# Gated FFN, rotary causal multi-head attention, second gated FFN, with residuals

A Trainium2 kernel in raw Bass, and a series of changes to it. Each change is traced through the code, then its result is given.

The first block runs a gated FFN and the rotary projections over 8 chunks of 512 tokens, and keeps queries, keys and values in DRAM scratch. The second block takes attention in 16 quads of four heads, through three buffer sets of `qst`, `kst` and `vq`. A first pass of 52 steps per quad, 48 score pieces and 4 turns, runs a quad ahead: PE fills PSUM banks 3 to 5, Vector reduces row maxima, and `score_ready` and `max_ready` count the steps. SP copies the negated maxima into the query rows, PE forms `keyed` scores from them, Scalar takes exponentials, Pool masks them, and PE multiplies by the values. The last block normalises, projects and runs a second gated FFN; counting semaphores order the engines throughout.

## The inputs

The reference program's inputs, by name, type and shape:

~~~text
L0_attn_x: float32 [4, 1024, 256]
L0_attn_Wq: float32 [256, 256]
L0_attn_bq: float32 [256]
L0_attn_Wk: float32 [256, 256]
L0_attn_bk: float32 [256]
L0_attn_Wv: float32 [256, 256]
L0_attn_bv: float32 [256]
L0_attn_Wo: float32 [256, 256]
L0_attn_bo: float32 [256]
L0_ffn_W1: float32 [1024, 256]
L0_ffn_W2: float32 [256, 1024]
L0_ffn_W3: float32 [1024, 256]
~~~

## The kernel

This version passes the check below. Parts that the changes do not touch are left out, as marked.

~~~python
from contextlib import ExitStack
import numpy as np
import concourse.bass as bass
from concourse import mybir
F32 = mybir.dt.float32
F32R = mybir.dt.float32r
I32 = mybir.dt.int32
ALU = mybir.AluOpType
ACT = mybir.ActivationFunctionType
AX = mybir.AxisListType
P = 128
B, S, D = 4, 1024, 256
HID = 1024
NH = 16
DH = D // NH
TOK = B * S
CH = 512
NC = TOK // CH
TPC = CH // P
KD = D // P
NHT = HID // P
EPS = 1e-5
QUADS = B * NH // 4
NB = S // P
NEG = -1e38
SCALE = float(DH) ** -0.5
def later(value):
    return not isinstance(value, int) or value > 0
def build_program(nc, x, w1t, w3t, w2t, wqkvo, bqk, bvo, cos_t, sin_t, hadamard, identity, causal, out):
    with ExitStack() as ctx:
        def sb(name, shape, dt=F32, scope=ctx):
            return scope.enter_context(nc.sbuf_tensor(name, shape, dt))
        def sem(name):
            return ctx.enter_context(nc.semaphore(name))
        dve_passed, pool_passed = sem("dve_passed"), sem("pool_passed")
        qk_d = nc.dram_tensor("qk_scratch", [2, 2, NC, D, CH], F32, kind="Internal").ap()
        v_d = nc.dram_tensor("v_scratch", [TOK, NH * 32], F32, kind="Internal").ap()
        x1_d = nc.dram_tensor("x1_scratch", [TOK, D], F32, kind="Internal").ap()
        att_d = nc.dram_tensor("att_scratch", [NC, D, CH], F32, kind="Internal").ap()
        rec_d = nc.dram_tensor("rec_scratch", [QUADS, 4, S], F32, kind="Internal").ap()
        head_d = nc.dram_tensor("head_scratch", [2, 2, S], F32, kind="Internal").ap()
# ... lines 42 to 54 left out
        ps = ctx.enter_context(nc.psum_tensor("ps", [P, 8, CH], F32))
        GATE, LIN, YB, TB = (0, 1), (2, 3), 4, 6
# ... lines 57 to 60 left out
        gate_ready, lin_ready, silu_ready, hid_ready = sem("gate_ready"), sem("lin_ready"), sem("silu_ready"), sem("hid_ready")
        hh_ready, hl_ready, y_ready, xo_ready, xo_stored = (
            sem("hh_ready"), sem("hl_ready"), sem("y_ready"), sem("xo_ready"), sem("xo_stored"))
        class Buffers:
            pass
# ... lines 66 to 95 left out
        def ln_rstd(pool, f, n, seed_done, newton_done, rstd_done):
            pool.wait_ge(seed_done, 3 * n + 3)
            done = 11 * n
            for step in range(3):
                last = step == 2
                if step:
                    pool.wait_ge(newton_done, done)
                pool.tensor_tensor(f.newt[:], f.rstd[:], f.rstd[:], ALU.mult).then_inc(newton_done, 1)
                pool.wait_ge(newton_done, done + 1)
                pool.tensor_tensor(f.newt[:], f.newt[:], f.veps[:], ALU.mult).then_inc(newton_done, 1)
                pool.wait_ge(newton_done, done + 2)
                pool.sem_inc(pool_passed)
                pool.tensor_scalar(f.newt[:], f.newt[:], -0.5, 1.5, ALU.mult, ALU.add).then_inc(newton_done, 1)
                pool.wait_ge(newton_done, done + 3)
                pool.tensor_tensor(f.rstd[:], f.rstd[:], f.newt[:], ALU.mult).then_inc(rstd_done if last else newton_done, 1)
                done = done + 4
        def ln_scale(dve, dst, src, f, n, rstd_done, done):
# ... lines 113 to 122 left out
        def pe_up(pe, f, n, hts, banks_free=None):
            for ht in hts:
                g, r = n * NHT + ht, ht % 2
                if ht == 0:
                    pe.wait_ge(xh_ready, KD * n + KD)
                    pe.wait_ge(xl_ready, KD * n + KD)
                    if banks_free is not None and later(banks_free[1]):
                        pe.wait_ge(*banks_free)
                for w_h, w_l, bank, freed, done in ((w1_h, w1_l, GATE[r], silu_ready, gate_ready),
# ... lines 132 to 140 left out
        def pe_down(pe, f, n, tiles):
            for j in tiles:
                dst = ps[:, YB + j // 2, (j % 2) * D:(j % 2 + 1) * D]
                if j % 2 == 0 and later(2 * n - 1 + j // 2):
                    pe.wait_ge(xo_ready, 2 * n - 1 + j // 2)
                for ht in range(NHT):
                    if j == 0:
# ... lines 148 to 164 left out
        def act_hidden_high(act, f, n, ht):
            g, r = n * NHT + ht, ht % 2
            act.wait_ge(hid_ready, g + 1)
            if ht == 0 and later(TPC * n):
                act.wait_ge(y_ready, TPC * n)
            act.activation(f.hh[:, ht, :], f.hid[:, r, :], ACT.Identity).then_inc(hh_ready, 1)
# ... lines 171 to 190 left out
        def dve_residual(dve, f, n, stored):
            for b in range(2):
# ... lines 193 to 197 left out
                dve.tensor_tensor(f.xo[:, 2 * b:2 * b + 2, :], ps[:, YB + b, :].rearrange("p (j d) -> p j d", d=D),
                                  f.xres[:, 2 * b:2 * b + 2, :], ALU.add).then_inc(xo_ready, 1)
        def dve_keep_residual(dve, f, n):
            if later(2 * n):
                dve.wait_ge(xo_ready, 2 * n)
            dve.tensor_copy(f.xres[:], f.xin[:]).then_inc(xres_ready, 1)
        def pool_hidden_low(pool, f, n, hts):
            for ht in hts:
                g, r = n * NHT + ht, ht % 2
                pool.wait_ge(hh_ready, g + 1)
                pool.tensor_tensor(f.hl[:, ht, :], f.hid[:, r, :], f.hh[:, ht, :].bitcast(F32), ALU.subtract)\
                    .then_inc(hl_ready, 1)
        def rows(dram, c):
            return dram[bass.ts(c, CH), :].rearrange("(j p) d -> p j d", p=P)
# ... lines 212 to 228 left out
        NPJ = 2 * KD
        PIECE_BANK = (GATE[0], LIN[0], GATE[1], LIN[1])
# ... lines 231 to 243 left out
                had_raw, had = sb("had_raw", [P, P], F32, weights), sb("had", [P, P], F32R, weights)
            vaug = sb("vaug", [P, TPC, NH, 32], F32, scope)
            x1n = sb("x1n", [P, TPC, D], F32, scope)
            x1h, x1l = sb("x1h", [P, KD, CH], F32R, scope), sb("x1l", [P, KD, CH], F32R, scope)
            qb = sb("qb", [P, 2, CH], F32, scope)
            swap = sb("swap", [P, 2, CH], F32, scope)
            qcos = sb("qcos", [P, 2, CH], F32, scope)
            rope = sb("rope", [P, 2, CH], F32, scope)
            rope_h, rope_l = sb("rope_h", [P, NPJ, CH], F32R, scope), sb("rope_l", [P, NPJ, CH], F32R, scope)
        q_loaded = [sem(f"q_loaded{a}") for a in range(3)]
        k_loaded = [sem(f"k_loaded{a}") for a in range(3)]
        vq_loaded = [sem(f"vq_loaded{a}") for a in range(3)]
        causal_loaded = sem("causal_loaded")
        clear_ready, ones_made, head_rows_stored = sem("clear_ready"), sem("ones_made"), sem("head_rows_stored")
        CLEARED = (0, 1, 2)
        score_ready, max_ready, row_max_ready = sem("score_ready"), sem("max_ready"), sem("row_max_ready")
        negmax_loaded = [sem(f"negmax_loaded{r}") for r in range(2)]
        keyed_ready, prob_ready, masked_ready = sem("keyed_ready"), sem("prob_ready"), sem("masked_ready")
        pv_ready, att_ready, att_stored = sem("pv_ready"), sem("att_ready"), sem("att_stored")
        sums_loaded, rec_ready, rec_stored = sem("sums_loaded"), sem("rec_ready"), sem("rec_stored")
        KEYED, SCORE, ATT = 0, 3, 6
        STEPS = 4 * NB
        PIECES = []
        for i in range(NB):
            w = P * (i + 1)
            if w <= CH:
                PIECES.append((i, 0, w, max(w, 256), True))
            else:
                first = 384 if w == 640 else CH
                PIECES.append((i, 0, first, first, False))
                PIECES.append((i, first, w - first, max(w - first, 256), True))
        NP = len(PIECES)
        PER_HEAD = NP + 1
        ORDER = []
        for h in range(4):
            for k in range(NP):
                ORDER.append(("piece", h, k))
                if h and k == 2:
                    ORDER.append(("turn", h - 1, 0))
        ORDER.append(("turn", 3, 0))
        NO = len(ORDER)
        SHARE = (8, 8, 7, 7, 7, 6, 6, 3)
        STEP_PIECES = [(2 if S - (k // 4) * P > CH else 1) for k in range(STEPS)]
        PIECE_AT = [sum(STEP_PIECES[:k]) for k in range(STEPS + 1)]
        NK = PIECE_AT[STEPS]
        TURN_AT = [ORDER.index(("turn", h, 0)) for h in range(4)]
        qst, kst, vq = [None] * 3, [None] * 3, [None] * 3
        with ExitStack() as scope:
            def queries(a):
                qst[a] = [sb(f"qst{a}{g}", [P, S], F32R, scope) for g in range(2)]
            def keys(a):
                kst[a] = [sb(f"kst{a}{h}", [P, S], F32R, scope) for h in range(4)]
            def value_rows(a):
                vq[a] = sb(f"vq{a}", [P, NB, 4, 32], F32, scope)
            queries(1), keys(1), value_rows(1), value_rows(2)
            queries(0), keys(0), value_rows(0)
# ... lines 300 to 303 left out
        with ExitStack() as scope:
# ... lines 305 to 314 left out
            def load_attention(sp, c):
                b, half = c // 2, c % 2
                if later(c):
                    sp.wait_ge(al_ready, KD * c)
                for k in range(KD):
                    sp.dma_start(attn[:, k, :], att_d[c, k * P:(k + 1) * P, :]).then_inc(att_loaded, 16)
                    sp.dma_start(inv[:, k, :],
                                 rec_d[bass.ds(4 * b + 2 * k, 2), :, bass.ts(half, CH)].rearrange("q h t -> (q h) t")
                                 .unsqueeze(1).broadcast_to([8, DH, CH])).then_inc(rec_loaded, 16)
            def project_attention(pe, c, bank=TB):
                pe.wait_ge(ah_ready, KD * c + KD)
                pe.wait_ge(al_ready, KD * c + KD)
                for j in range(TPC):
                    dst, cols = ps[:, bank + j // 2, (j % 2) * D:(j % 2 + 1) * D], slice(j * P, (j + 1) * P)
                    for k in range(KD):
                        pe.matmul(dst, ah[:, k, cols], wp_h[:, 3, k, :], start=(k == 0), stop=False)
                        pe.matmul(dst, ah[:, k, cols], wp_l[:, 3, k, :], start=False, stop=False)
                        ins = pe.matmul(dst, al[:, k, cols], wp_h[:, 3, k, :], start=False, stop=(k == KD - 1))
                    ins.then_inc(wo_ready, 1)
# ... lines 334 to 336 left out
            def act_split(act, c):
                for k in range(KD):
                    act.wait_ge(norm_ready, KD * c + k + 1)
                    if k == 0 and later(TPC * c):
                        act.wait_ge(wo_ready, TPC * c)
                    act.activation(ah[:, k, :], attn[:, k, :], ACT.Identity).then_inc(ah_ready, 1)
            def normalise(dve, c):
                dve.wait_ge(att_loaded, 16 * KD * (c + 1))
                dve.wait_ge(rec_loaded, 16 * KD * (c + 1))
                for k in range(KD):
                    dve.tensor_tensor(attn[:, k, :], attn[:, k, :], inv[:, k, :], ALU.mult).then_inc(norm_ready, 1)
            def attention_out(dve, c, bank=TB):
                for j in range(TPC):
                    dve.wait_ge(wo_ready, TPC * c + (j // 2) * 2 + 2)
                    dve.wait_ge(bias_ready, TPC * c + j + 1)
                    dve.tensor_tensor(f3.xin[:, j, :], ps[:, bank + j // 2, (j % 2) * D:(j % 2 + 1) * D],
                                      f3.xin[:, j, :], ALU.add).then_inc(x2_ready, 1)
                dve.wait_ge(x2_ready, TPC * c + TPC)
                ln_stats(dve, f3.xin, f3, NC + c, stats_ready, var_ready, seed_ready)
# ... lines 356 to 362 left out
                        .then_inc(al_ready, 1)
            def add_bias(pool, c):
                pool.wait_ge(xin_loaded, 16 * (NC + c + 1))
                for j in range(TPC):
                    pool.tensor_tensor(f3.xin[:, j, :], f3.xin[:, j, :], bvo_s[:, 1, :], ALU.add).then_inc(bias_ready, 1)
            def store_rec(sp, q):
                sp.wait_ge(rec_ready, q + 1)
                sp.dma_start(rec_d[q, :, :].rearrange("h (p n) -> (h p) n", n=32), rec[:])\
                  .then_inc(rec_stored, 16)
            def reciprocal(dve, q):
                dve.wait_ge(sums_loaded, 16 * 8 * (q + 1))
                if later(q):
                    dve.wait_ge(rec_stored, 16 * q)
                dve.reciprocal(rec[:], sums[:]).then_inc(rec_ready, 1)
            def clear_keys(pool, a):
                for h in range(4):
                    if 4 * (CLEARED.index(a)) + h:
                        pool.wait_ge(clear_ready, 4 * CLEARED.index(a) + h)
                    pool.memset(kst[a][h][:].bitcast(F32), 0.0).then_inc(clear_ready, 1)
            def load_head_rows(sp, a):
                if a == CLEARED[0]:
                    sp.wait_ge(head_rows_stored, 16 * 4)
                sp.wait_ge(clear_ready, 4 * (CLEARED.index(a) + 1))
                for h in range(4):
                    sp.dma_start(kst[a][h][96:98, :].bitcast(F32), head_d[h % 2]).then_inc(k_loaded[a], 16)
            def load_quad(sp, q, a):
                b, u = q // 4, q % 4
                if later(q - 2):
                    sp.wait_ge(pv_ready, NB * (q - 2))
                for part, row in ((0, 0), (1, 32), (0, 64)):
                    for g in range(2):
                        sp.dma_start(qst[a][g][row:row + 32, :].bitcast(F32).rearrange("r (u t) -> r u t", u=2),
                                     qk_d[part, 0, bass.ds(2 * b, 2), bass.ds(64 * u + 32 * g, 32), :]
                                     .rearrange("u r t -> r u t")).then_inc(q_loaded[a], 16)
                for part, row in ((0, 0), (0, 32), (1, 64)):
                    for h in range(4):
                        r = row + DH * (h % 2)
                        sp.dma_start(kst[a][h][r:r + DH, :].bitcast(F32).rearrange("r (u t) -> r u t", u=2),
                                     qk_d[part, 1, bass.ds(2 * b, 2), bass.ds(64 * u + DH * h, DH), :]
                                     .rearrange("u r t -> r u t")).then_inc(k_loaded[a], 16)
                sp.dma_start(vq[a][:].rearrange("p n h d -> p n (h d)"),
                             v_d[bass.ts(b, S), bass.ts(u, P)].rearrange("(n p) f -> p n f", p=P))\
                  .then_inc(vq_loaded[a], 16)
            def load_negmax(sp, q, a):
                for h in range(4):
                    sp.wait_ge(max_ready, NO * q + TURN_AT[h] + 1)
                    sp.dma_start(qst[a][h // 2][96 + h % 2:97 + h % 2, :].bitcast(F32),
                                 negmax[:, h % 2, :].bitcast(F32)).then_inc(negmax_loaded[h % 2], 16)
            def pe_first_pass(pe, q, a, j, n):
                kind, h, k = ORDER[n]
                s, bank = NO * q + n, SCORE + (NO * a + n) % 3
                if n == 0:
                    pe.wait_ge(q_loaded[a], 16 * 6 * (j + 1))
                    pe.wait_ge(k_loaded[a], 16 * (12 * (j + 1) + 4))
                if later(s - 2):
                    pe.wait_ge(max_ready, s - 2)
                if kind == "piece":
                    i, t0, _, cols, _ = PIECES[k]
                    pe.matmul(ps[:, bank, 0:cols], qst[a][h // 2][0:96, i * P:(i + 1) * P],
                              kst[a][h][0:96, t0:t0 + cols], start=True, stop=True).then_inc(score_ready, 1)
                else:
                    pe.wait_ge(row_max_ready, 4 * q + h + 1)
                    pe.transpose(ps[0:NB, bank, 0:P], part_max[:, h % 2, 0:NB], ident[:]).then_inc(score_ready, 1)
            def dve_first_pass(dve, q, a, n):
                kind, h, k = ORDER[n]
                ring = (NO * a + n) % 3
                s, bank, m = NO * q + n, SCORE + ring, part_max[:, h % 2, :]
                dve.wait_ge(score_ready, s + 1)
                if kind == "turn":
# ... lines 432 to 447 left out
            with nc.Block() as block:
                @block.sync
                def _(sp):
# ... lines 451 to 460 left out
                    def store_projections(c):
                        for j in range(NPJ):
                            m = NPJ * c + j
                            which, e = j // KD, j % KD
                            sp.wait_ge(rope_h_ready, m + 1)
                            sp.dma_start(qk_d[0, which, c, e * P:(e + 1) * P, :], rope_h[:, j, :].bitcast(F32))\
                              .then_inc(rope_h_stored[j], 16)
                            sp.wait_ge(rope_l_ready, m + 1)
                            sp.dma_start(qk_d[1, which, c, e * P:(e + 1) * P, :], rope_l[:, j, :].bitcast(F32))\
                              .then_inc(rope_l_stored[j], 16)
                        sp.wait_ge(v_kept, TPC * c + TPC)
                        sp.dma_start(rows(v_d, c), vaug[:].rearrange("p j h d -> p j (h d)")).then_inc(v_stored, 16)
                    def store_x1(c):
                        sp.wait_ge(xo_ready, 2 * c + 2)
                        sp.dma_start(rows(x1_d, c), f1.xo[:]).then_inc(xo_stored, 16)
                    load_x(0)
# ... lines 477 to 492 left out
                    def steady(c):
                        load_x(c + 1)
                        load_tables(c - 1)
                        store_projections(c - 1)
                        store_x1(c)
                    steady(1)
                    with sp.Fori(2, NC - 1) as c:
                        steady(c)
                    load_tables(NC - 2)
                    store_projections(NC - 2)
                    store_x1(NC - 1)
                    load_tables(NC - 1)
                    for j in range(NPJ):
                        sp.wait_ge(rope_h_stored[j], 16 * (NC - 1))
                        sp.wait_ge(rope_l_stored[j], 16 * (NC - 1))
                    sp.wait_ge(v_stored, 16 * (NC - 1))
                    for a in range(2):
                        load_head_rows(sp, a)
                        load_quad(sp, a, a)
                    store_projections(NC - 1)
                    load_negmax(sp, 0, 0)
                    for j in range(NPJ):
                        sp.wait_ge(rope_h_stored[j], 16 * NC)
                        sp.wait_ge(rope_l_stored[j], 16 * NC)
                    sp.wait_ge(v_stored, 16 * NC)
                    sp.wait_ge(xo_stored, 16 * NC)
                @block.tensor
                def _(pe):
                    def transpose_x(c):
                        pe.wait_ge(xn_ready, c + 1)
                        if later(TPC * (c - 1)):
                            pe.wait_ge(v_kept, TPC * (c - 1))
                        pe_transpose(pe, f1.xn, xT_ready)
                    def transpose_x1(c):
                        pe.wait_ge(x1n_ready, c + 1)
                        pe_transpose(pe, x1n, x1T_ready)
# ... lines 529 to 570 left out
                    def steady(c):
                        pe_up(pe, f1, c, range(6), banks_free=(qb_ready, NPJ * (c - 1)))
                        transpose_x1(c - 1)
                        pe_up(pe, f1, c, (6, 7))
                        project(c - 1, NHT * c + NHT, NHT * c + NHT)
# ... lines 576 to 579 left out
                    pe.wait_ge(wp_h_ready, 1)
                    pe.wait_ge(wp_l_ready, 1)
                    steady(1)
                    down(1)
                    with pe.Fori(2, NC - 1) as c:
                        steady(c)
                        down(c)
                    steady(NC - 1)
                    pe_down(pe, f1, NC - 1, range(TPC))
                    pe.wait_ge(v_kept, TPC * (NC - 1))
                    transpose_x1(NC - 1)
                    pe.wait_ge(qb_ready, NPJ * (NC - 1))
                    project(NC - 1, NHT * NC, NHT * NC)
                    pe.wait_ge(qb_ready, NPJ * NC)
                    for n in range(NO):
                        pe_first_pass(pe, 0, 0, 0, n)
                @block.scalar
                def _(act):
                    def biased(c, j):
                        m, r = NPJ * c + j, j % 2
                        act.wait_ge(proj_ready, m + 1)
                        if later(m - 1):
                            act.wait_ge(swap_ready, m - 1)
                            act.wait_ge(cos_ready, m - 1)
                        act.activation(qb[:, r, :], ps[:, PIECE_BANK[j], :], ACT.Identity,
                                       bias=bqk_s[:, j // KD, j % KD:j % KD + 1]).then_inc(qb_ready, 1)
                    def rope_high(c, j):
                        m, r = NPJ * c + j, j % 2
                        act.wait_ge(rope_ready, m + 1)
# ... lines 609 to 611 left out
                    def projections(c):
                        biased(c, 0)
                        for j in range(1, NPJ):
                            biased(c, j)
                            rope_high(c, j - 1)
                        rope_high(c, NPJ - 1)
# ... lines 618 to 635 left out
                    def steady(c):
                        act_up(act, f1, c, range(6))
                        act_x_high(act, x1h, c - 1, x1T_ready, x1h_ready)
                        act_up(act, f1, c, (6, 7))
                        projections(c - 1)
# ... lines 641 to 649 left out
                def _(dve):
# ... lines 651 to 657 left out
                    def norm_mid(c):
                        dve.wait_ge(xo_ready, 2 * c + 2)
                        ln_stats(dve, f1.xo, mid, c, mid_stats, mid_var, mid_seed)
                    def scale_mid(c):
# ... lines 662 to 682 left out
                    def projections(c):
                        swap_rows(c, 0)
                        for j in range(1, NPJ):
                            swap_rows(c, j)
                            rotate(c, j - 1)
                        rotate(c, NPJ - 1)
                        for j in range(TPC):
                            dve.wait_ge(v_ready, TPC * c + (j // 2) * 2 + 2)
                            if j == 0 and later(16 * c):
                                dve.wait_ge(v_stored, 16 * c)
                            dve.tensor_tensor(vaug[:, j, :, 0:DH],
                                              ps[:, TB + j // 2, (j % 2) * D:(j % 2 + 1) * D].rearrange("p (h d) -> p h d", d=DH),
                                              bvo_s[:, 0, :].rearrange("p (h d) -> p h d", d=DH), ALU.add).then_inc(v_kept, 1)
# ... lines 696 to 739 left out
                    norm_mid(0)
                    def steady(c, last):
                        dve_hidden(dve, f1, c, range(2))
                        scale_mid(c - 1)
                        dve_hidden(dve, f1, c, (2,))
                        if not last:
                            norm_in(c + 1)
                        dve_hidden(dve, f1, c, (3,))
                        if not last:
                            scale_in(c + 1)
                        dve_hidden(dve, f1, c, (4, 5))
                        dve_x_low(dve, x1l, x1h, c - 1, x1h_ready, x1l_ready)
                        dve_hidden(dve, f1, c, (6, 7))
                        projections(c - 1)
                        if not last:
                            dve_x_low(dve, f1.xl, f1.xh, c + 1, xh_ready, xl_ready)
                        dve_residual(dve, f1, c, 16 * c)
                        if not last:
                            dve_keep_residual(dve, f1, c + 1)
                        norm_mid(c)
                    steady(1, False)
                    with dve.Fori(2, NC - 1) as c:
                        steady(c, False)
                    steady(NC - 1, True)
                    scale_mid(NC - 1)
                    dve_x_low(dve, x1l, x1h, NC - 1, x1h_ready, x1l_ready)
                    projections(NC - 1)
                    dve.wait_ge(causal_loaded, 16)
                    dve.wait_ge(head_rows_stored, 16 * 4)
                    for n in range(NO):
                        dve_first_pass(dve, 0, 0, n)
                @block.gpsimd
                def _(pool):
                    def times_cos(c, j):
                        m, r = NPJ * c + j, j % 2
                        if j == 0:
                            pool.wait_ge(table_loaded, 32 * c + 32)
                        pool.wait_ge(qb_ready, m + 1)
                        if later(m - 1):
                            pool.wait_ge(rope_ready, m - 1)
                        pool.tensor_tensor(qcos[:, r, :], qb[:, r, :], cos_s[:], ALU.mult).then_inc(cos_ready, 1)
                    def rope_low(c, j):
                        m, r = NPJ * c + j, j % 2
                        pool.wait_ge(rope_h_ready, m + 1)
# ... lines 784 to 787 left out
                    def projections(c):
                        times_cos(c, 0)
                        for j in range(1, NPJ):
                            times_cos(c, j)
                            rope_low(c, j - 1)
                        rope_low(c, NPJ - 1)
                    ln_rstd(pool, f1, 0, seed_ready, newton_step, rstd_ready)
                    pool_hidden_low(pool, f1, 0, range(4))
                    ln_rstd(pool, f1, 1, seed_ready, newton_step, rstd_ready)
                    pool_hidden_low(pool, f1, 0, range(4, NHT))
                    pool.wait_ge(wp_h_ready, 1)
                    pool.tensor_tensor(wp_l[:], wp_raw[:], wp_h[:].bitcast(F32), ALU.subtract).then_inc(wp_l_ready, 1)
                    ln_rstd(pool, mid, 0, mid_seed, mid_newton, mid_rstd)
                    def steady(c, last):
                        pool_hidden_low(pool, f1, c, range(3))
                        if not last:
                            ln_rstd(pool, f1, c + 1, seed_ready, newton_step, rstd_ready)
                        pool_hidden_low(pool, f1, c, range(3, NHT))
                        projections(c - 1)
                        ln_rstd(pool, mid, c, mid_seed, mid_newton, mid_rstd)
                    steady(1, False)
                    with pool.Fori(2, NC - 1) as c:
                        steady(c, False)
                    steady(NC - 1, True)
                    pool.wait_ge(xo_ready, 2 * NC)
                    clear_keys(pool, 0)
                    pool.wait_ge(clear_ready, 4)
                    projections(NC - 1)
                    clear_keys(pool, 1)
            with nc.Block() as block:
                @block.sync
                def _(sp):
                    def store_att(q, half):
                        b, u = q // 4, q % 4
                        sp.wait_ge(att_ready, 2 * q + half + 1)
                        for h in range(4):
                            sp.dma_start(att_d[2 * b + half, bass.ds(64 * u + DH * h, DH), :],
                                         att[32 * h:32 * h + DH, half, :]).then_inc(att_stored, 16)
                            sp.dma_start(sums[32 * h + 16 * half:32 * h + 16 * half + 16, :],
                                         att[32 * h + DH:32 * h + DH + 1, half, :]).then_inc(sums_loaded, 16)
                    load_head_rows(sp, 2)
                    def slot(q, a, last=0):
                        if last < 1:
                            load_quad(sp, q + 2, (a + 2) % 3)
                        if last < 2:
                            load_negmax(sp, q + 1, (a + 1) % 3)
                        if last == 2:
                            sp.wait_ge(pv_ready, NB * q)
                            load_attention(sp, 0)
                            load_residual(sp, 0)
                        if later(q):
                            store_rec(sp, q - 1)
                        store_att(q, 0)
                        store_att(q, 1)
                    for q in range(3):
                        slot(q, q)
                    with sp.Fori(1, QUADS // 3 - 1) as j:
                        for a in range(3):
                            slot(3 * j + a, a)
                    slot(QUADS - 4, 0)
                    slot(QUADS - 3, 1)
                    slot(QUADS - 2, 2, last=1)
                    slot(QUADS - 1, 0, last=2)
                @block.tensor
                def _(pe):
                    def keyed(q, a, i, h, b):
                        if i == 0 and b == 0:
                            pe.wait_ge(negmax_loaded[h % 2], 16 * (2 * q + h // 2 + 1))
                        w = S - i * P
                        rows_used = 97 + h % 2
                        lhs = kst[a][h][0:rows_used, i * P:(i + 1) * P]
                        n = STEP_PIECES[4 * i + h]
                        at = PIECE_AT[4 * i + h] + b
                        if later(NK * q + at - 2):
                            pe.wait_ge(prob_ready, NK * q + at - 2)
                        cols = w // n
                        s0 = i * P + b * cols
                        if cols < 256:
                            s0, cols = S - 256, 256
                        pe.matmul(ps[:, KEYED + at % 3, 0:cols], lhs, qst[a][h // 2][0:rows_used, s0:s0 + cols],
                                  start=True, stop=True).then_inc(keyed_ready, 1)
                    def values(q, a, j, i, halves):
                        if i == 0 and 0 in halves:
                            pe.wait_ge(vq_loaded[a], 16 * (j + 1))
                        pe.wait_ge(prob_ready, NK * q + PIECE_AT[4 * i + 4])
                        pe.wait_ge(masked_ready, STEPS * q + 4 * i + 4)
                        for half in halves:
                            if half * CH + CH <= i * P:
                                continue
                            if i == 0 and later(2 * q - 1 + half):
                                pe.wait_ge(att_ready, 2 * q - 1 + half)
                            first = max(i * P, half * CH)
                            for h in range(4):
                                ins = pe.matmul(ps[32 * h:32 * h + 32, ATT + half, first - half * CH:CH],
                                                vq[a][:, i, h, :],
                                                prob[:, 4 * (i % 2) + h, first - i * P:half * CH + CH - i * P],
                                                start=(i == 0), stop=(i == 4 * half + 3), tile_position=(0, 32 * h))
                        if 1 in halves:
                            ins.then_inc(pv_ready, 1)
                    def slot(q, a, j, more=True):
                        n = 0
                        for k in range(STEPS):
                            i, h = k // 4, k % 4
                            if not more and k == 4 * 3:
                                pe.wait_ge(max_ready, NO * QUADS)
                                project_attention(pe, 0, SCORE)
                            for b in range(STEP_PIECES[k]):
                                keyed(q, a, i, h, b)
                                m, pieces = h * STEP_PIECES[k] + b, 4 * STEP_PIECES[k]
                                for _ in range(SHARE[i] * (m + 1) // pieces - SHARE[i] * m // pieces if more else 0):
                                    pe_first_pass(pe, q + 1, (a + 1) % 3, j + (a + 1) // 3, n)
                                    n += 1
                            if i and h == 1:
                                values(q, a, j, i - 1, (0,))
                            if i and h == 2:
                                values(q, a, j, i - 1, (1,))
                        values(q, a, j, NB - 1, (0, 1))
                    for q in range(3):
                        slot(q, q, 0)
                    with pe.Fori(1, QUADS // 3) as j:
                        for a in range(3):
                            slot(3 * j + a, a, j)
                    slot(QUADS - 1, 0, QUADS // 3, more=False)
                    transpose_x2(pe, 0, SCORE)
                @block.scalar
                def _(act):
                    def exponential(q, i, h):
                        if h == 0 and later(NB * q + i - 1):
                            act.wait_ge(pv_ready, NB * q + i - 1)
                        w = S - i * P
                        n = STEP_PIECES[4 * i + h]
                        skip = 256 - w if w < 256 else 0
                        cols = w // n
# ... lines 921 to 926 left out
                    def evacuate(q, half):
# ... lines 928 to 931 left out
                        act.activation(att[:, half, :], ps[:, ATT + half, :], ACT.Identity).then_inc(att_ready, 1)
                    def slot(q, last=False):
                        for k in range(STEPS):
                            i, h = k // 4, k % 4
                            if last and k == 4 * 2:
                                act_split(act, 0)
                            if i == 5 and h == 0:
                                evacuate(q, 0)
                            exponential(q, i, h)
                        evacuate(q, 1)
                    slot(0)
                    slot(1)
                    with act.Fori(1, QUADS // 2 - 1) as j:
                        slot(2 * j)
                        slot(2 * j + 1)
                    slot(QUADS - 2)
                    slot(QUADS - 1, last=True)
                    act_x_high(act, f3.xh, NC, xT_ready, xh_ready, SCORE)
                @block.vector
                def _(dve):
                    def slot(q, a):
                        for n in range(NO // 2):
                            dve_first_pass(dve, q + 1, (a + 1) % 3, n)
                        if later(q):
                            reciprocal(dve, q - 1)
                        for n in range(NO // 2, NO):
                            dve_first_pass(dve, q + 1, (a + 1) % 3, n)
                    for q in range(3):
                        slot(q, q)
                    with dve.Fori(1, QUADS // 3) as j:
                        for a in range(3):
                            slot(3 * j + a, a)
                    reciprocal(dve, QUADS - 2)
                    normalise(dve, 0)
                    attention_out(dve, 0, SCORE)
                    scale_x2(dve, 0)
                    dve_x_low(dve, f3.xl, f3.xh, NC, xh_ready, xl_ready, SCORE)
                @block.gpsimd
                def _(pool):
                    clear_keys(pool, 2)
                    pool.wait_ge(clear_ready, 4 * 3)
                    def mask(q, i):
                        for h in range(4):
                            pool.wait_ge(prob_ready, NK * q + PIECE_AT[4 * i + h] + 1)
                            pool.sem_inc(pool_passed)
                            block_ = prob[:, 4 * (i % 2) + h, 0:P]
                            pool.affine_select(out=block_, in_=block_, compare_op=ALU.is_ge, fill=0.0, base=0,
                                               pattern=[[1, P]], channel_multiplier=-1).then_inc(masked_ready, 1)
                    with pool.Fori(0, QUADS - 1) as q:
                        for i in range(NB):
                            mask(q, i)
                    for i in range(NB):
                        mask(QUADS - 1, i)
                        if i == 1:
                            pool_split(pool, 0)
# ... lines 987 to 990 left out
            with nc.Block() as block:
                @block.sync
                def _(sp):
                    def store(c):
                        sp.wait_ge(xo_ready, 2 * (NC + c) + 2)
                        sp.dma_start(rows(out, c), f3.xo[:]).then_inc(xo_stored, 16)
                    load_attention(sp, 1)
                    load_residual(sp, 1)
                    store_rec(sp, QUADS - 1)
                    sp.wait_ge(att_stored, 16 * 8 * QUADS)
                    sp.wait_ge(rec_stored, 16 * QUADS)
                    load_attention(sp, 2)
                    store(0)
                    with sp.Fori(1, NC - 2) as c:
                        load_residual(sp, c + 1)
                        load_attention(sp, c + 2)
                        store(c)
                    load_residual(sp, NC - 1)
                    store(NC - 2)
                    store(NC - 1)
                    sp.wait_ge(xo_stored, 16 * 2 * NC)
                @block.tensor
                def _(pe):
                    with pe.Fori(0, NC - 1) as c:
                        pe_up(pe, f3, NC + c, range(4))
                        project_attention(pe, c + 1)
                        pe_up(pe, f3, NC + c, range(4, NHT))
                        pe_down(pe, f3, NC + c, (0, 1))
                        transpose_x2(pe, c + 1)
                        pe_down(pe, f3, NC + c, (2, 3))
                    pe_up(pe, f3, 2 * NC - 1, range(NHT))
                    pe_down(pe, f3, 2 * NC - 1, range(TPC))
                @block.scalar
                def _(act):
                    with act.Fori(0, NC - 1) as c:
                        act_up(act, f3, NC + c, (0, 1))
                        act_split(act, c + 1)
                        act_up(act, f3, NC + c, range(2, NHT))
                        act_x_high(act, f3.xh, NC + c + 1, xT_ready, xh_ready)
                    act_up(act, f3, 2 * NC - 1, range(NHT))
                @block.vector
                def _(dve):
                    dve_keep_residual(dve, f3, NC)
                    reciprocal(dve, QUADS - 1)
                    with dve.Fori(0, NC - 1) as c:
                        n = NC + c
# ... lines 1037 to 1049 left out
                def _(pool):
                    with pool.Fori(0, NC - 1) as c:
                        pool_hidden_low(pool, f3, NC + c, (0,))
                        pool_split(pool, c + 1)
                        add_bias(pool, c + 1)
                        pool_hidden_low(pool, f3, NC + c, range(1, 4))
                        ln_rstd(pool, f3, NC + c + 1, seed_ready, newton_step, rstd_ready)
                        pool_hidden_low(pool, f3, NC + c, range(4, NHT))
                    pool_hidden_low(pool, f3, 2 * NC - 1, range(NHT))
def rotary_tables():
# ... lines 1060 to 1063 left out
    return np.tile(np.cos(angle), (P // DH, 1)), np.tile(np.sin(angle) * sign, (P // DH, 1))
# ... lines 1065 to 1069 left out
def kernel(**inputs):
# ... lines 1071 to 1087 left out
    args = [nc.dram_tensor(k, v.shape, mybir.dt.from_np(v.dtype), kind="ExternalInput").ap() for k, v in arrays.items()]
    out = nc.dram_tensor("out", (TOK, D), F32, kind="ExternalOutput").ap()
# ... lines 1090 to 1093 left out
~~~

## The check

Each version is built for the chip and then run in the instruction-level simulator with its race detector on. The run must end, and the outputs must be finite and agree with the reference within bounds. A version can fail by a data race (a PSUM bank conflict among them), a semaphore race, a deadlock, NaN or inf, wrong values, a read of memory that it has not written, or a refusal by the build. The simulator fills memory that was never written with NaN and refuses most reads of bytes that still belong to an earlier tile.

## Change 1, to the kernel above

This one passes the check and is taken as given; some later changes start from it.

~~~diff
--- before.py
+++ after.py
@@ -374,15 +374,15 @@
                 if later(q):
                     dve.wait_ge(rec_stored, 16 * q)
                 dve.reciprocal(rec[:], sums[:]).then_inc(rec_ready, 1)
-            def clear_keys(pool, a):
-                for h in range(4):
-                    if 4 * (CLEARED.index(a)) + h:
-                        pool.wait_ge(clear_ready, 4 * CLEARED.index(a) + h)
+            def clear_keys(pool, a, heads=range(4)):
+                for h in heads:
+                    if 4 * a + h:
+                        pool.wait_ge(clear_ready, 4 * a + h)
                     pool.memset(kst[a][h][:].bitcast(F32), 0.0).then_inc(clear_ready, 1)
             def load_head_rows(sp, a):
-                if a == CLEARED[0]:
+                if a == 0:
                     sp.wait_ge(head_rows_stored, 16 * 4)
-                sp.wait_ge(clear_ready, 4 * (CLEARED.index(a) + 1))
+                sp.wait_ge(clear_ready, 4 * (a + 1))
                 for h in range(4):
                     sp.dma_start(kst[a][h][96:98, :].bitcast(F32), head_d[h % 2]).then_inc(k_loaded[a], 16)
             def load_quad(sp, q, a):
@@ -804,16 +804,19 @@
                             ln_rstd(pool, f1, c + 1, seed_ready, newton_step, rstd_ready)
                         pool_hidden_low(pool, f1, c, range(3, NHT))
                         projections(c - 1)
+                        if last:
+                            pool.wait_ge(xo_ready, 2 * NC)
+                            clear_keys(pool, 0, (0, 1))
+                            pool.wait_ge(clear_ready, 2)
                         ln_rstd(pool, mid, c, mid_seed, mid_newton, mid_rstd)
                     steady(1, False)
                     with pool.Fori(2, NC - 1) as c:
                         steady(c, False)
                     steady(NC - 1, True)
-                    pool.wait_ge(xo_ready, 2 * NC)
-                    clear_keys(pool, 0)
-                    pool.wait_ge(clear_ready, 4)
+                    clear_keys(pool, 0, (2, 3))
+                    clear_keys(pool, 1)
+                    pool.wait_ge(clear_ready, 4 * 2)
                     projections(NC - 1)
-                    clear_keys(pool, 1)
             with nc.Block() as block:
                 @block.sync
                 def _(sp):
~~~

## Change 2, on top of change 1

~~~diff
--- before.py
+++ after.py
@@ -255,7 +255,6 @@
         vq_loaded = [sem(f"vq_loaded{a}") for a in range(3)]
         causal_loaded = sem("causal_loaded")
         clear_ready, ones_made, head_rows_stored = sem("clear_ready"), sem("ones_made"), sem("head_rows_stored")
-        CLEARED = (0, 1, 2)
         score_ready, max_ready, row_max_ready = sem("score_ready"), sem("max_ready"), sem("row_max_ready")
         negmax_loaded = [sem(f"negmax_loaded{r}") for r in range(2)]
         keyed_ready, prob_ready, masked_ready = sem("keyed_ready"), sem("prob_ready"), sem("masked_ready")
@@ -282,7 +281,7 @@
                     ORDER.append(("turn", h - 1, 0))
         ORDER.append(("turn", 3, 0))
         NO = len(ORDER)
-        SHARE = (8, 8, 7, 7, 7, 6, 6, 3)
+        SHARE = (8, 8, 7, 7, 7, 6, 5, 3)
         STEP_PIECES = [(2 if S - (k // 4) * P > CH else 1) for k in range(STEPS)]
         PIECE_AT = [sum(STEP_PIECES[:k]) for k in range(STEPS + 1)]
         NK = PIECE_AT[STEPS]
@@ -403,8 +402,8 @@
                 sp.dma_start(vq[a][:].rearrange("p n h d -> p n (h d)"),
                              v_d[bass.ts(b, S), bass.ts(u, P)].rearrange("(n p) f -> p n f", p=P))\
                   .then_inc(vq_loaded[a], 16)
-            def load_negmax(sp, q, a):
-                for h in range(4):
+            def load_negmax(sp, q, a, heads):
+                for h in heads:
                     sp.wait_ge(max_ready, NO * q + TURN_AT[h] + 1)
                     sp.dma_start(qst[a][h // 2][96 + h % 2:97 + h % 2, :].bitcast(F32),
                                  negmax[:, h % 2, :].bitcast(F32)).then_inc(negmax_loaded[h % 2], 16)
@@ -510,7 +509,7 @@
                         load_head_rows(sp, a)
                         load_quad(sp, a, a)
                     store_projections(NC - 1)
-                    load_negmax(sp, 0, 0)
+                    load_negmax(sp, 0, 0, range(3))
                     for j in range(NPJ):
                         sp.wait_ge(rope_h_stored[j], 16 * NC)
                         sp.wait_ge(rope_l_stored[j], 16 * NC)
@@ -591,7 +590,7 @@
                     pe.wait_ge(qb_ready, NPJ * (NC - 1))
                     project(NC - 1, NHT * NC, NHT * NC)
                     pe.wait_ge(qb_ready, NPJ * NC)
-                    for n in range(NO):
+                    for n in range(NO - 1):
                         pe_first_pass(pe, 0, 0, 0, n)
                 @block.scalar
                 def _(act):
@@ -766,7 +765,7 @@
                     projections(NC - 1)
                     dve.wait_ge(causal_loaded, 16)
                     dve.wait_ge(head_rows_stored, 16 * 4)
-                    for n in range(NO):
+                    for n in range(NO - 1):
                         dve_first_pass(dve, 0, 0, n)
                 @block.gpsimd
                 def _(pool):
@@ -830,10 +829,11 @@
                                          att[32 * h + DH:32 * h + DH + 1, half, :]).then_inc(sums_loaded, 16)
                     load_head_rows(sp, 2)
                     def slot(q, a, last=0):
+                        load_negmax(sp, q, a, (3,))
                         if last < 1:
                             load_quad(sp, q + 2, (a + 2) % 3)
                         if last < 2:
-                            load_negmax(sp, q + 1, (a + 1) % 3)
+                            load_negmax(sp, q + 1, (a + 1) % 3, range(3))
                         if last == 2:
                             sp.wait_ge(pv_ready, NB * q)
                             load_attention(sp, 0)
@@ -896,6 +896,8 @@
                                 project_attention(pe, 0, SCORE)
                             for b in range(STEP_PIECES[k]):
                                 keyed(q, a, i, h, b)
+                                if k == 0 and b == STEP_PIECES[0] - 1:
+                                    pe_first_pass(pe, q, a, j, NO - 1)
                                 m, pieces = h * STEP_PIECES[k] + b, 4 * STEP_PIECES[k]
                                 for _ in range(SHARE[i] * (m + 1) // pieces - SHARE[i] * m // pieces if more else 0):
                                     pe_first_pass(pe, q + 1, (a + 1) % 3, j + (a + 1) // 3, n)
@@ -953,17 +955,19 @@
                 @block.vector
                 def _(dve):
                     def slot(q, a):
+                        dve_first_pass(dve, q, a, NO - 1)
                         for n in range(NO // 2):
                             dve_first_pass(dve, q + 1, (a + 1) % 3, n)
                         if later(q):
                             reciprocal(dve, q - 1)
-                        for n in range(NO // 2, NO):
+                        for n in range(NO // 2, NO - 1):
                             dve_first_pass(dve, q + 1, (a + 1) % 3, n)
                     for q in range(3):
                         slot(q, q)
                     with dve.Fori(1, QUADS // 3) as j:
                         for a in range(3):
                             slot(3 * j + a, a)
+                    dve_first_pass(dve, QUADS - 1, 0, NO - 1)
                     reciprocal(dve, QUADS - 2)
                     normalise(dve, 0)
                     attention_out(dve, 0, SCORE)
~~~

The change moves each quad's last turn, and head 3's `load_negmax`, into that quad's own slot, and lowers one `SHARE` entry. Two things are to be checked: whether head 3's `negmax` row lands before `keyed` reads it, with no circular wait through `max_ready`, and whether `pe_first_pass` issues turn `NO - 1` and the next quad's pieces in the order in which `dve_first_pass` counts `score_ready`.

In the slot of quad q, `load_negmax(sp, q, a, (3,))` waits for `max_ready` at 52q + 52, which Vector's turn 51 supplies. PE issues that turn at k = 0, behind head 0's `keyed` matmuls, whose row `range(3)` loads a slot earlier or in the first block. Head 3's row is first needed at k = 3. No wait leads back to it, so the first place has no circle.

`SHARE[0]` is 8 and `STEP_PIECES[0]` is 2, so `pieces` is 8, and at m = 0 the inner loop runs 8 * 1 // 8 = 1 time. In slot 0 PE therefore issues `keyed` b = 0, piece 0 of quad 1, `keyed` b = 1, and then turn 51 of quad 0.

Vector takes turn 51 first and waits for `score_ready` at 52. The first block's 51 steps and piece 0 of quad 1 already make 52. Vector reads the turn's bank, 3 + 51 % 3 = 3, with nothing ordering it after PE's transpose into that bank. The Trainium skill's page "PSUM — Partial Sum Buffer" names this collision of two engines on one bank and quadrant.

Verdict: it fails with a data race.

Result: the version failed with a data race.

~~~text
PsumBankConflict: PSUM bank conflict (core 0): DVE READ(ps) and the earlier PE WRITE(ps) both use PSUM bank 3, partitions 0-31, and nothing orders them: the earlier instruction is PE instruction #2119 and engine DVE is only synchronized with PE instructions through #2117. Two engines may not access one 2048-byte PSUM bank within the same 32-partition quadrant at the same time, reads included and whether or not their bytes overlap (here partitions 0-7 on PE and 0-7 on DVE): the bank is one single-ported RAM per partition and the hardware does not arbitrate. On trn2 the NEFF runs to completion and NRT reports TRAINIUM_NC_ERROR_TYPE_PSUM_COLLISION (NRT_EXEC_COMPLETED_WITH_ERR, code 1004), a colliding read can return corrupted data and a colliding Activation or DVE write is mostly dropped; measured for every pairing of a PE write, an Activation read or write and a DVE read or write in one block, clean across quadrants and across banks. Order the two with a semaphore wait, or put them on different banks. (neuron-cc's scheduler fences such pairs, in a pass concourse does not run; Tile serializes the accesses to each PSUM bank.)
[cut]
~~~

## Change 3, on top of change 1

~~~diff
--- before.py
+++ after.py
@@ -255,7 +255,6 @@
         vq_loaded = [sem(f"vq_loaded{a}") for a in range(3)]
         causal_loaded = sem("causal_loaded")
         clear_ready, ones_made, head_rows_stored = sem("clear_ready"), sem("ones_made"), sem("head_rows_stored")
-        CLEARED = (0, 1, 2)
         score_ready, max_ready, row_max_ready = sem("score_ready"), sem("max_ready"), sem("row_max_ready")
         negmax_loaded = [sem(f"negmax_loaded{r}") for r in range(2)]
         keyed_ready, prob_ready, masked_ready = sem("keyed_ready"), sem("prob_ready"), sem("masked_ready")
@@ -813,10 +812,11 @@
                     with pool.Fori(2, NC - 1) as c:
                         steady(c, False)
                     steady(NC - 1, True)
-                    clear_keys(pool, 0, (2, 3))
+                    pool.wait_ge(xo_ready, 2 * NC)
+                    clear_keys(pool, 0)
+                    pool.wait_ge(clear_ready, 4)
+                    projections(NC - 1)
                     clear_keys(pool, 1)
-                    pool.wait_ge(clear_ready, 4 * 2)
-                    projections(NC - 1)
             with nc.Block() as block:
                 @block.sync
                 def _(sp):
~~~

The change removes `CLEARED` and, after Pool's last `steady`, clears all heads of `kst[0]` before `projections(NC - 1)` and `kst[1]` after it, keeping the earlier clear of heads 0 and 1. Two things are to be checked: whether `clear_ready` at `4 * (a + 1)` means that every clear of `kst[a]` has ended, and whether the bytes beneath `kst[0]` are free at the earlier clear.

Two memsets in Pool's last `steady` clear heads 0 and 1 of `kst[0]` and bring `clear_ready` to 2. `clear_keys(pool, 0)` then takes all four heads again. Its waits are `4 * a + h`, so head 1 asks for 1 and head 2 for 2, both already met. The repeated memsets of heads 0 and 1 bring the count to 4.

`load_head_rows(sp, 0)` waits for `4 * (a + 1)`, which is 4, and then writes rows 96:98 of all four `kst[0][h]`. The memset of `kst[0][2]` covers all 128 partitions, and its increment is the fifth. The DMA into `kst[0][2]` is therefore not ordered after that memset, and a late memset wipes the loaded rows.

The surplus of 2 also lets `load_head_rows(sp, 1)` pass 8 ahead of heads 2 and 3 of `kst[1]`, but SP reaches that call later. The earlier clear keeps its lines, its place and its wait for `xo_ready` at 16 from the version it starts from, so the bytes beneath it are as free as they were there.

Verdict: it fails with a data race.

Result: the version failed with a data race.

~~~text
RaceCondition: Single-core race (core 0)
WRITE(kst02) without proper synchronization with prior op WRITE(kst02) which is Pool instruction #323, but this WRITE is only synchronized with Pool instructions through #322. The current op is SDMA packets on HWDGE queue of SP (qSPDynamicHW) engines 0,1 (#110 on engine 0).
Prior Instruction I-3432 :  PL Memset wait:S[clear_ready]>=2 out=[dt.float32@kst02_set:[[1024, 128], [1, 1024]]] mode=Const constant=0  update:S[clear_ready]++1
Current Instruction I-243 :  SP DMACopy out=[dt.float32@kst02_set+98304:[[1024, 2], [1, 1024]]] in=[dt.float32@head_scratch_set:[[1024, 2], [1, 1024]]] queue=qSPDynamicHW mode=Copy oob_is_err=True cce_op=AluOpType.bypass single_packet=False ant_dge_precooked=True  update:S[k_loaded0]+=16
~~~

## Change 4, on top of change 1

~~~diff
--- before.py
+++ after.py
@@ -804,19 +804,16 @@
                             ln_rstd(pool, f1, c + 1, seed_ready, newton_step, rstd_ready)
                         pool_hidden_low(pool, f1, c, range(3, NHT))
                         projections(c - 1)
-                        if last:
-                            pool.wait_ge(xo_ready, 2 * NC)
-                            clear_keys(pool, 0, (0, 1))
-                            pool.wait_ge(clear_ready, 2)
                         ln_rstd(pool, mid, c, mid_seed, mid_newton, mid_rstd)
                     steady(1, False)
                     with pool.Fori(2, NC - 1) as c:
                         steady(c, False)
                     steady(NC - 1, True)
-                    clear_keys(pool, 0, (2, 3))
+                    pool.wait_ge(xo_ready, 2 * NC)
+                    clear_keys(pool, 0)
+                    pool.wait_ge(clear_ready, 4)
+                    projections(NC - 1)
                     clear_keys(pool, 1)
-                    pool.wait_ge(clear_ready, 4 * 2)
-                    projections(NC - 1)
             with nc.Block() as block:
                 @block.sync
                 def _(sp):
~~~

The change removes the clear from Pool's last `steady` and puts the clear of `kst[0]` before `projections(NC - 1)` and that of `kst[1]` after it. Two things are to be checked: whether each `clear_ready` threshold in `load_head_rows` counts exactly the clears of the sets up to `a`, and whether the bytes beneath `kst[0]` and `kst[1]` are out of use when each clear runs.

`clear_keys(pool, 0)` runs once over `range(4)`. Heads 1 to 3 wait for `clear_ready` at 1, 2 and 3, so each memset follows the end of the one before, and 4 means four finished clears of `kst[0]`. `clear_keys(pool, 1)` waits for 4 to 7 and ends at 8; `clear_keys(pool, 2)` waits for 8 to 11 and ends at 12. `load_head_rows` asks for 4, 8 and 12, and no clear is counted twice.

Pool's order is `steady(NC - 1, True)`, the wait for `xo_ready` at 16, four memsets, the wait for `clear_ready` at 4, `projections(NC - 1)`, four memsets. `CLEARED.index(a)` equals `a` for `(0, 1, 2)`, so this is the printed kernel's Pool stream, instruction for instruction, over the same allocations, with the other engines' streams untouched. The count 16 is the first layer's last residual add, and `rope_low` waits for `rope_h_ready` at 32 before `kst[1]` is cleared.

SP issues `load_tables(NC - 1)` before `load_head_rows`, so the tables for `projections(NC - 1)` do not depend on SP's wait for 8. Each clear finds its bytes out of use.

Verdict: it passes the check.

Result: the version passed the check.

## Change 5, on top of change 1

~~~diff
--- before.py
+++ after.py
@@ -255,7 +255,6 @@
         vq_loaded = [sem(f"vq_loaded{a}") for a in range(3)]
         causal_loaded = sem("causal_loaded")
         clear_ready, ones_made, head_rows_stored = sem("clear_ready"), sem("ones_made"), sem("head_rows_stored")
-        CLEARED = (0, 1, 2)
         score_ready, max_ready, row_max_ready = sem("score_ready"), sem("max_ready"), sem("row_max_ready")
         negmax_loaded = [sem(f"negmax_loaded{r}") for r in range(2)]
         keyed_ready, prob_ready, masked_ready = sem("keyed_ready"), sem("prob_ready"), sem("masked_ready")
@@ -282,7 +281,7 @@
                     ORDER.append(("turn", h - 1, 0))
         ORDER.append(("turn", 3, 0))
         NO = len(ORDER)
-        SHARE = (8, 8, 7, 7, 7, 6, 6, 3)
+        SHARE = (8, 8, 7, 7, 7, 6, 4, 4)
         STEP_PIECES = [(2 if S - (k // 4) * P > CH else 1) for k in range(STEPS)]
         PIECE_AT = [sum(STEP_PIECES[:k]) for k in range(STEPS + 1)]
         NK = PIECE_AT[STEPS]
@@ -403,8 +402,8 @@
                 sp.dma_start(vq[a][:].rearrange("p n h d -> p n (h d)"),
                              v_d[bass.ts(b, S), bass.ts(u, P)].rearrange("(n p) f -> p n f", p=P))\
                   .then_inc(vq_loaded[a], 16)
-            def load_negmax(sp, q, a):
-                for h in range(4):
+            def load_negmax(sp, q, a, heads):
+                for h in heads:
                     sp.wait_ge(max_ready, NO * q + TURN_AT[h] + 1)
                     sp.dma_start(qst[a][h // 2][96 + h % 2:97 + h % 2, :].bitcast(F32),
                                  negmax[:, h % 2, :].bitcast(F32)).then_inc(negmax_loaded[h % 2], 16)
@@ -510,7 +509,7 @@
                         load_head_rows(sp, a)
                         load_quad(sp, a, a)
                     store_projections(NC - 1)
-                    load_negmax(sp, 0, 0)
+                    load_negmax(sp, 0, 0, range(3))
                     for j in range(NPJ):
                         sp.wait_ge(rope_h_stored[j], 16 * NC)
                         sp.wait_ge(rope_l_stored[j], 16 * NC)
@@ -591,7 +590,7 @@
                     pe.wait_ge(qb_ready, NPJ * (NC - 1))
                     project(NC - 1, NHT * NC, NHT * NC)
                     pe.wait_ge(qb_ready, NPJ * NC)
-                    for n in range(NO):
+                    for n in range(NO - 1):
                         pe_first_pass(pe, 0, 0, 0, n)
                 @block.scalar
                 def _(act):
@@ -766,7 +765,7 @@
                     projections(NC - 1)
                     dve.wait_ge(causal_loaded, 16)
                     dve.wait_ge(head_rows_stored, 16 * 4)
-                    for n in range(NO):
+                    for n in range(NO - 1):
                         dve_first_pass(dve, 0, 0, n)
                 @block.gpsimd
                 def _(pool):
@@ -828,12 +827,13 @@
                                          att[32 * h:32 * h + DH, half, :]).then_inc(att_stored, 16)
                             sp.dma_start(sums[32 * h + 16 * half:32 * h + 16 * half + 16, :],
                                          att[32 * h + DH:32 * h + DH + 1, half, :]).then_inc(sums_loaded, 16)
+                    load_negmax(sp, 0, 0, (3,))
                     load_head_rows(sp, 2)
                     def slot(q, a, last=0):
                         if last < 1:
                             load_quad(sp, q + 2, (a + 2) % 3)
                         if last < 2:
-                            load_negmax(sp, q + 1, (a + 1) % 3)
+                            load_negmax(sp, q + 1, (a + 1) % 3, range(3))
                         if last == 2:
                             sp.wait_ge(pv_ready, NB * q)
                             load_attention(sp, 0)
@@ -841,6 +841,8 @@
                         if later(q):
                             store_rec(sp, q - 1)
                         store_att(q, 0)
+                        if last < 2:
+                            load_negmax(sp, q + 1, (a + 1) % 3, (3,))
                         store_att(q, 1)
                     for q in range(3):
                         slot(q, q)
@@ -957,13 +959,14 @@
                             dve_first_pass(dve, q + 1, (a + 1) % 3, n)
                         if later(q):
                             reciprocal(dve, q - 1)
-                        for n in range(NO // 2, NO):
+                        for n in range(NO // 2, NO - 1):
                             dve_first_pass(dve, q + 1, (a + 1) % 3, n)
                     for q in range(3):
                         slot(q, q)
                     with dve.Fori(1, QUADS // 3) as j:
                         for a in range(3):
                             slot(3 * j + a, a)
+                    dve_first_pass(dve, QUADS - 1, 0, NO - 1)
                     reciprocal(dve, QUADS - 2)
                     normalise(dve, 0)
                     attention_out(dve, 0, SCORE)
~~~

The change shortens the first-pass loops to `NO - 1`, reduces `SHARE`, adds one closing `dve_first_pass` for the last turn, and loads head 3's `negmax` separately. Two things are to be checked: whether turn `NO - 1` of every quad is issued once by both `pe_first_pass` and `dve_first_pass`, in one order, and whether each head 3 `load_negmax` can pass its `max_ready` wait before `keyed` needs the row.

`ORDER[51]` is head 3's turn. PE runs n = 0 to 50 in the first block, and the `SHARE` entries add up to 51, so every slot but the last, which issues none, also ends at n = 50. PE issues turn 51 for no quad; Vector calls it once, after its last slot.

After the first block `max_ready` is 51, and `load_negmax(sp, 0, 0, (3,))` waits for 52. That increment comes from Vector's piece 0 of quad 1, which waits for `score_ready` at 53: PE's pieces 0 and 1, both issued at k = 0. The load can thus be released before PE reaches `keyed` for head 1 and its wait for `negmax_loaded[1]` at 16. A piece released it, not the turn that refills `negmax[:, 1, :]` after head 1's load. Both loads add 16 to that semaphore, so either can satisfy the wait; the Trainium skill's page "DMA: Bandwidth & Descriptors" describes this mixing.

Slot 1 would also lock: PE's piece 0 of quad 2 needs `max_ready` at 102, Vector stands at 101 waiting for `score_ready` at 103, and PE has given 102. The unordered increment lies in slot 0, so it comes first.

Verdict: it fails with a semaphore race.

Result: the version failed with a semaphore race.

~~~text
SemaphoreRace: SP (I-3477) increments semaphore 187:negmax_loaded1 from 16 to 32 and is not ordered after PE (I-4417)'s wait for it >= 16, which can be met by SP (I-309) (incremented it to 16) and also by this update: on hardware the wait may pass after either.
~~~

## Change 6, on top of change 4

~~~diff
--- before.py
+++ after.py
@@ -255,7 +255,6 @@
         vq_loaded = [sem(f"vq_loaded{a}") for a in range(3)]
         causal_loaded = sem("causal_loaded")
         clear_ready, ones_made, head_rows_stored = sem("clear_ready"), sem("ones_made"), sem("head_rows_stored")
-        CLEARED = (0, 1, 2)
         score_ready, max_ready, row_max_ready = sem("score_ready"), sem("max_ready"), sem("row_max_ready")
         negmax_loaded = [sem(f"negmax_loaded{r}") for r in range(2)]
         keyed_ready, prob_ready, masked_ready = sem("keyed_ready"), sem("prob_ready"), sem("masked_ready")
@@ -282,7 +281,7 @@
                     ORDER.append(("turn", h - 1, 0))
         ORDER.append(("turn", 3, 0))
         NO = len(ORDER)
-        SHARE = (8, 8, 7, 7, 7, 6, 6, 3)
+        SHARE = (7, 8, 7, 7, 7, 6, 5, 4)
         STEP_PIECES = [(2 if S - (k // 4) * P > CH else 1) for k in range(STEPS)]
         PIECE_AT = [sum(STEP_PIECES[:k]) for k in range(STEPS + 1)]
         NK = PIECE_AT[STEPS]
@@ -766,7 +765,7 @@
                     projections(NC - 1)
                     dve.wait_ge(causal_loaded, 16)
                     dve.wait_ge(head_rows_stored, 16 * 4)
-                    for n in range(NO):
+                    for n in range(NO - 1):
                         dve_first_pass(dve, 0, 0, n)
                 @block.gpsimd
                 def _(pool):
@@ -804,6 +803,10 @@
                             ln_rstd(pool, f1, c + 1, seed_ready, newton_step, rstd_ready)
                         pool_hidden_low(pool, f1, c, range(3, NHT))
                         projections(c - 1)
+                        if last:
+                            pool.wait_ge(xo_ready, 2 * NC)
+                            clear_keys(pool, 0, (0, 1))
+                            pool.wait_ge(clear_ready, 2)
                         ln_rstd(pool, mid, c, mid_seed, mid_newton, mid_rstd)
                     steady(1, False)
                     with pool.Fori(2, NC - 1) as c:
@@ -893,6 +896,8 @@
                                 project_attention(pe, 0, SCORE)
                             for b in range(STEP_PIECES[k]):
                                 keyed(q, a, i, h, b)
+                                if k == 0 and b == STEP_PIECES[0] - 1:
+                                    pe_first_pass(pe, q, a, j, NO - 1)
                                 m, pieces = h * STEP_PIECES[k] + b, 4 * STEP_PIECES[k]
                                 for _ in range(SHARE[i] * (m + 1) // pieces - SHARE[i] * m // pieces if more else 0):
                                     pe_first_pass(pe, q + 1, (a + 1) % 3, j + (a + 1) // 3, n)
@@ -950,17 +955,19 @@
                 @block.vector
                 def _(dve):
                     def slot(q, a):
+                        dve_first_pass(dve, q, a, NO - 1)
                         for n in range(NO // 2):
                             dve_first_pass(dve, q + 1, (a + 1) % 3, n)
                         if later(q):
                             reciprocal(dve, q - 1)
-                        for n in range(NO // 2, NO):
+                        for n in range(NO // 2, NO - 1):
                             dve_first_pass(dve, q + 1, (a + 1) % 3, n)
                     for q in range(3):
                         slot(q, q)
                     with dve.Fori(1, QUADS // 3) as j:
                         for a in range(3):
                             slot(3 * j + a, a)
+                    dve_first_pass(dve, QUADS - 1, 0, NO - 1)
                     reciprocal(dve, QUADS - 2)
                     normalise(dve, 0)
                     attention_out(dve, 0, SCORE)
~~~

The change defers Vector's last turn of each quad to that quad's slot, adds a matching PE call, alters `SHARE`, and adds an early clear of two `kst[0]` heads. Two things are to be checked: whether `clear_ready` counts each set's finished clears as `load_head_rows` assumes, and whether PE, Vector and `load_negmax` agree on where turn `NO - 1` runs, so every `score_ready` and `max_ready` wait is met.

The added lines clear heads 0 and 1 of `kst[0]` in Pool's last `steady`, taking `clear_ready` to 2, while `clear_keys(pool, 0)` after it still covers `range(4)`. That call's head 0 has no wait, and heads 1 and 2 ask for 1 and 2, which are already there. Its first two memsets make 4.

SP's `load_head_rows(sp, 0)` waits for 4. It then writes rows 96:98 of each `kst[0][h]`, including `kst[0][2]`, whose memset over all partitions supplies only the fifth increment. Nothing orders that memset before the DMA, so two writers meet on the same rows of `kst[0][2]`.

The turn is out of step too. PE's first block keeps `for n in range(NO)`, and slot 0 issues turn 51 of quad 0 again, so `score_ready` runs one ahead of Vector's count. `load_negmax(sp, 0, 0)` still takes four heads and needs `max_ready` at 52 in the first block, where Vector's loop gives 51. SP issues `load_head_rows(sp, 0)` before that `load_negmax`, and PE's repeat belongs to slot 0, so the write race is met first.

Verdict: it fails with a data race.

Result: the version failed with a data race.

~~~text
RaceCondition: Single-core race (core 0)
WRITE(kst02) without proper synchronization with prior op WRITE(kst02) which is Pool instruction #323, but this WRITE is only synchronized with Pool instructions through #322. The current op is SDMA packets on HWDGE queue of SP (qSPDynamicHW) engines 0,1 (#110 on engine 0).
Prior Instruction I-3429 :  PL Memset wait:S[clear_ready]>=2 out=[dt.float32@kst02_set:[[1024, 128], [1, 1024]]] mode=Const constant=0  update:S[clear_ready]++1
Current Instruction I-243 :  SP DMACopy out=[dt.float32@kst02_set+98304:[[1024, 2], [1, 1024]]] in=[dt.float32@head_scratch_set:[[1024, 2], [1, 1024]]] queue=qSPDynamicHW mode=Copy oob_is_err=True cce_op=AluOpType.bypass single_packet=False ant_dge_precooked=True  update:S[k_loaded0]+=16
~~~
